# A change to a kernel

A Trainium2 kernel in Tile. Each change is traced through the code before it is run; then its result is given, and at the end why.

## The inputs

From the reference program:

~~~python
kernel_name = 'mk_macaron_d1_jaxref_r8_32f7de'
~~~

The reference program's inputs, by name, type and shape:

~~~text
L0_attn_x: float32 [8, 512, 128]
L0_attn_q_w: float32 [128, 128]
L0_attn_q_b: float32 [128]
L0_attn_kv_w: float32 [128, 256]
L0_attn_kv_b: float32 [256]
L0_attn_o_w: float32 [128, 128]
L0_attn_o_b: float32 [128]
L0_ffn_ln_gamma: float32 [128]
L0_ffn_ln_beta: float32 [128]
L0_ffn_abel_w: float32 [128, 128]
L0_ffn_abel_b: float32 [128]
L0_ffn_moe_gate_w: float32 [128, 8]
L0_ffn_moe_gate_b: float32 [8]
L0_ffn_ew1: float32 [8, 128, 256]
L0_ffn_eb1: float32 [8, 256]
L0_ffn_ew2: float32 [8, 256, 128]
L0_ffn_eb2: float32 [8, 128]
L0_ffn_gens: float32 [3, 128, 128]
L0_ffn_gc_w: float32 [256, 1]
L0_ffn_gc_b: float32 [1]
~~~

## The kernel

This version passes the check below.

~~~python
from contextlib import ExitStack
import concourse.bass as bass
import concourse.tile as tile
from concourse import mybir
from concourse.masks import make_identity
from concourse._compat import with_exitstack
F32 = mybir.dt.float32
AF = mybir.ActivationFunctionType
ALU = mybir.AluOpType
AX = mybir.AxisListType
PSUM = bass.MemoryType.PSUM
DRAM = bass.MemoryType.DRAM
P = 128
NB, S = 8, 512
TT = S // P
NH, HD = 16, 8
NG, GH = 4, 4
NE = 8
NHH = 2
NROT = 3
EPS = 1e-5
NEG = -1.0e30
SQUARINGS = 20
TAYLOR = 8
R_KEY, R_QUERY, R_MAX, R_ALL = 8, 9, 10, 32
C_GAMMA, C_BETA, C_ABEL, C_GCA, C_GCM = 0, 1, 2, 3, 4
C_QB, C_KB, C_EB1, N_COLS = 5, 9, 13, 29
W_GATE, W_VB, W_OB, W_GCB, N_ROWS = 0, 8, 136, 264, 265
@with_exitstack
def tile_macaron(
    ctx: ExitStack,
    tc: tile.TileContext,
    x: bass.AP,
    qk_w: bass.AP,
    v_w: bass.AP,
    o_w: bass.AP,
    cols: bass.AP,
    rows: bass.AP,
    gate_w: bass.AP,
    abel_w: bass.AP,
    ew1: bass.AP,
    ew2: bass.AP,
    eb2: bass.AP,
    gens: bass.AP,
    alibi_q: bass.AP,
    alibi_k: bass.AP,
    rank: bass.AP,
    out: bass.AP,
):
    nc = tc.nc
    V, A, G, T = nc.vector, nc.scalar, nc.gpsimd, nc.tensor
    const = ctx.enter_context(tc.tile_pool(name="const", bufs=1))
    stat = ctx.enter_context(tc.tile_pool(name="stat", bufs=2))
    xs = [const.tile([P, TT, P], F32, name=f"x{b}", tag=f"x{b}") for b in range(NB)]
    def load_x(b):
        nc.sync.dma_start(out=xs[b], in_=x[b].rearrange("(t p) d -> p t d", p=P))
    def load(shape, src, name):
        t = const.tile(shape, F32, name=name, tag=name)
        nc.sync.dma_start(out=t, in_=src)
        return t
    load_x(0)
    load_x(1)
    cs = load([P, N_COLS], cols, "cs")
    rw = load([P, N_ROWS], rows.partition_broadcast(P), "rw")
    rk = load([P, NE], rank.partition_broadcast(P), "rk")
    gw = load([P, NE], gate_w, "gw")
    aw = load([P, P], abel_w, "aw")
    e2b = load([NE, P], eb2, "e2b")
    gn = load([P, NROT, P], gens.rearrange("n p d -> p n d"), "gn")
    w1 = load([P, NE, NHH * P], ew1.rearrange("e d h -> d e h"), "w1")
    w2 = load([P, NE * NHH, P], ew2.rearrange("e (c p) d -> p (e c) d", p=P), "w2")
    for b in range(2, NB):
        load_x(b)
    qkw = load([P, 2, NG, P], qk_w, "qkw")
    vw = load([P, P], v_w, "vw")
    ow = load([P, P], o_w, "ow")
    aq = load([P, S], alibi_q, "aq")
    ak = load([P, NG, S], alibi_k, "ak")
    ident = const.tile([P, P], F32, name="ident", tag="ident")
    make_identity(nc, ident)
    eps_c = const.tile([P, 1], F32, name="eps_c", tag="eps_c")
    G.memset(eps_c, EPS)
    eye2 = const.tile([P, 2, P], F32, name="eye2", tag="eye2")
    for i in range(2):
        G.tensor_copy(eye2[:, i, :], ident)
    mask_q = const.tile([P, S], F32, name="mask_q", tag="mask_q")
    G.memset(mask_q, 0.0)
    G.affine_select(
        out=mask_q[:, S - P :], in_=mask_q[:, S - P :], pattern=[[-1, P]],
        compare_op=ALU.is_ge, fill=NEG, base=0, channel_multiplier=1,
    )
    mask_k = const.tile([P, 2, P], F32, name="mask_k", tag="mask_k")
    G.memset(mask_k, 0.0)
    for i in range(2):
        G.affine_select(
            out=mask_k[:, i, :], in_=mask_k[:, i, :], pattern=[[1, P]],
            compare_op=ALU.is_ge, fill=NEG, base=0, channel_multiplier=-1,
        )
    gc_b = const.tile([P, 2, P], F32, name="gc_b", tag="gc_b")
    G.memset(gc_b, 1.0)
    for i, c in enumerate((C_GCA, C_GCM)):
        G.tensor_scalar(
            gc_b[:, i, :], gc_b[:, i, :], cs[:, c : c + 1], None, ALU.mult
        )
    half_gcb = const.tile([P, 1], F32, name="half_gcb", tag="half_gcb")
    V.tensor_scalar(half_gcb, rw[:, W_GCB : W_GCB + 1], 0.5, None, ALU.mult)
    rot = const.tile([P, P], F32, name="rot", tag="rot")
    def layer_norm(src, dst, name):
        n = len(src)
        st = stat.tile([P, n * TT, 6], F32, name=f"st{name}", tag=f"st{n}")
        mv = stat.tile([P, n * TT, 2], F32, name=f"mv{name}", tag=f"mv{n}")
        rs = stat.tile([P, n * TT], F32, name=f"rs{name}", tag=f"rs{n}")
        for i in range(n):
            for t in range(TT):
                V.bn_stats(st[:, i * TT + t, :], src[i][:, t, :])
        for t in range(n * TT):
            V.bn_aggr(mv[:, t, :], st[:, t, :])
        A.activation(rs, mv[:, :, 1], AF.Sqrt, bias=eps_c)
        V.reciprocal(rs, rs)
        for i in range(n):
            for t in range(TT):
                j = i * TT + t
                V.tensor_scalar(
                    dst[i][:, t, :], src[i][:, t, :], mv[:, j, 0:1], rs[:, j : j + 1],
                    ALU.subtract, ALU.mult,
                )
    def rotation_steps(work, psum):
        b = [work.tile([P, 2, P], F32, name=f"rb{i}", tag=f"rb{i}", bufs=1) for i in range(NROT)]
        cur = [None] * NROT
        for i in range(NROT):
            V.tensor_scalar(b[i][:, 0, :], gn[:, i, :], 0.5**SQUARINGS, None, ALU.mult)
            pt = psum.tile([P, 2, P], F32, name=f"rt{i}", tag="misc")
            T.transpose(pt[:, 0, :], b[i][:, 0, :], ident)
            V.tensor_copy(b[i][:, 1, :], pt[:, 0, :])
            cur[i] = work.tile([P, 2, P], F32, name=f"rc{i}", tag=f"rc{i}")
            V.scalar_tensor_tensor(
                cur[i], b[i], 1.0 / TAYLOR, eye2, ALU.mult, ALU.add
            )
        yield
        def product(left, right, name):
            pp = psum.tile([P, 2, P], F32, name=name, tag="misc")
            for j in range(2):
                T.matmul(pp[:, j, :], left[:, 1 - j, :], right[:, j, :], start=True, stop=True)
            return pp
        for k in range(TAYLOR - 1, -SQUARINGS, -1):
            for i in range(NROT):
                old = cur[i]
                new = work.tile([P, 2, P], F32, name=f"rc{i}_{k}", tag=f"rc{i}")
                if k > 0:
                    pp = product(b[i], old, f"rp{i}_{k}")
                else:
                    pp = product(old, old, f"rp{i}_{k}")
                if k > 1:
                    V.scalar_tensor_tensor(new, pp, 1.0 / k, eye2, ALU.mult, ALU.add)
                elif k == 1:
                    V.tensor_copy(new, pp)
                else:
                    V.scalar_tensor_tensor(new, old, 2.0, pp, ALU.mult, ALU.add)
                cur[i] = new
            yield
        full = []
        for i in range(NROT):
            f = work.tile([P, 2, P], F32, name=f"rf{i}", tag=f"rc{i}")
            V.tensor_add(f, cur[i], eye2)
            full.append(f)
        acc = full[NROT - 1][:, 0, :]
        for i in range(NROT - 2, -1, -1):
            pp = psum.tile([P, P], F32, name=f"rr{i}", tag="misc")
            T.matmul(pp, full[i][:, 1, :], acc, start=True, stop=True)
            acc = rot if i == 0 else work.tile([P, P], F32, name=f"ra{i}", tag=f"ra{i}", bufs=1)
            V.tensor_copy(acc, pp)
            yield
    def feed_forward(n, last):
        with ExitStack() as ph:
            keep = ph.enter_context(tc.tile_pool(name=f"f{n}keep", bufs=4))
            two = ph.enter_context(tc.tile_pool(name=f"f{n}two", bufs=2))
            hid = ph.enter_context(tc.tile_pool(name=f"f{n}hid", bufs=5))
            route = ph.enter_context(tc.tile_pool(name=f"f{n}route", bufs=2))
            dram = ph.enter_context(tc.tile_pool(name=f"f{n}dram", bufs=4, space=DRAM))
            ps_h = ph.enter_context(tc.tile_pool(name=f"f{n}psh", bufs=3, space=PSUM))
            ps_m = ph.enter_context(tc.tile_pool(name=f"f{n}psm", bufs=2, space=PSUM))
            ps_x = ph.enter_context(tc.tile_pool(name=f"f{n}psx", bufs=3, space=PSUM))
            made = {}
            def prepare(p):
                bs = (2 * p, 2 * p + 1)
                nt = 2 * TT
                x1 = [keep.tile([P, TT, P], F32, name=f"x1_{n}_{b}", tag="x1") for b in bs]
                xh = [two.tile([P, TT, P], F32, name=f"xh_{n}_{b}", tag="xh") for b in bs]
                layer_norm([xs[b] for b in bs], x1, f"a{n}_{p}")
                layer_norm(x1, xh, f"b{n}_{p}")
                xT = []
                pl = ps_x.tile([P, nt, NE], F32, name=f"pl{n}_{p}", tag="misc")
                for i, b in enumerate(bs):
                    pt = ps_x.tile([P, TT, P], F32, name=f"pt{n}_{b}", tag="misc")
                    for t in range(TT):
                        T.transpose(pt[:, t, :], xh[i][:, t, :], ident)
                    xt = keep.tile([P, S], F32, name=f"xT{n}_{b}", tag="xT")
                    V.tensor_scalar(
                        xt, pt.rearrange("p t q -> p (t q)"),
                        cs[:, C_GAMMA : C_GAMMA + 1], cs[:, C_BETA : C_BETA + 1],
                        ALU.mult, ALU.add,
                    )
                    xT.append(xt)
                for i in range(2):
                    for t in range(TT):
                        T.matmul(
                            pl[:, i * TT + t, :], xT[i][:, t * P : (t + 1) * P], gw,
                            start=True, stop=True,
                        )
                def r3(name):
                    return route.tile([P, nt, NE], F32, name=f"{name}{n}_{p}", tag=name)
                def r2(name):
                    return route.tile([P, nt], F32, name=f"{name}{n}_{p}", tag=name)
                def wide(ap):
                    return ap.unsqueeze(2).to_broadcast([P, nt, NE])
                rank_b = rk.unsqueeze(1).to_broadcast([P, nt, NE])
                lg = r3("lg")
                V.tensor_tensor(
                    lg, pl, rw[:, W_GATE : W_GATE + NE].unsqueeze(1).to_broadcast([P, nt, NE]),
                    ALU.add,
                )
                def pick(lg, k):
                    top, hot, first = r2(f"top{k}"), r3(f"hot{k}"), r2(f"first{k}")
                    V.tensor_reduce(top, lg, AX.X, ALU.max)
                    V.tensor_tensor(hot, lg, wide(top), ALU.is_equal)
                    V.tensor_tensor(hot, hot, rank_b, ALU.mult)
                    V.tensor_reduce(first, hot, AX.X, ALU.max)
                    V.tensor_tensor(hot, hot, wide(first), ALU.is_equal)
                    return top, hot
                top1, hot1 = pick(lg, 1)
                rest = r3("rest")
                V.scalar_tensor_tensor(rest, hot1, -3.0e38, lg, ALU.mult, ALU.add)
                top2, hot2 = pick(rest, 2)
                wa, wb = r2("wa"), r2("wb")
                V.tensor_sub(wb, top2, top1)
                A.activation(wb, wb, AF.Exp)
                V.tensor_scalar_add(wa, wb, 1.0)
                V.reciprocal(wa, wa)
                V.tensor_mul(wb, wb, wa)
                V.tensor_tensor(hot1, hot1, wide(wa), ALU.mult)
                V.tensor_tensor(hot2, hot2, wide(wb), ALU.mult)
                V.tensor_add(hot1, hot1, hot2)
                for i, b in enumerate(bs):
                    pw = ps_x.tile([NE, S], F32, name=f"pw{n}_{b}", tag="misc")
                    for t in range(TT):
                        T.transpose(pw[:, t * P : (t + 1) * P], hot1[:, i * TT + t, :], ident)
                    wT = keep.tile([NE, S], F32, name=f"wT{n}_{b}", tag="wT")
                    V.tensor_copy(wT, pw)
                    wd = dram.tile([NE, S], F32, name=f"wd{n}_{b}", tag="wd")
                    nc.sync.dma_start(out=wd, in_=wT)
                    wB = two.tile([P, NE, S], F32, name=f"wB{n}_{b}", tag="wB")
                    nc.sync.dma_start(out=wB, in_=wd.partition_broadcast(P))
                    made[b] = (x1[i], xT[i], wT, wB)
            def experts(b, between):
                x1, xT, wT, wB = made[b]
                macc = ps_m.tile([P, S], F32, name=f"macc{n}_{b}", tag="macc")
                abT = two.tile([P, S], F32, name=f"abT{n}_{b}", tag="abT")
                ahead = []
                def add(e, c, hs):
                    i = e * NHH + c
                    T.matmul(macc, w2[:, i, :], hs, start=(i == 0), stop=False)
                for s in range(NE * NHH + 1):
                    e, c = divmod(s - 1, NHH)
                    hp = ps_h.tile([P, S], F32, name=f"hp{n}_{b}_{s}", tag="hp")
                    if s == 0:
                        T.matmul(hp, aw, xT, start=True, stop=True)
                        A.activation(abT, hp, AF.Gelu, bias=cs[:, C_ABEL : C_ABEL + 1])
                        continue
                    T.matmul(hp, w1[:, e, c * P : (c + 1) * P], xT, start=True, stop=True)
                    hs = hid.tile([P, S], F32, name=f"hs{n}_{b}_{s}", tag="hs")
                    k = C_EB1 + s - 1
                    A.activation(hs, hp, AF.Gelu, bias=cs[:, k : k + 1])
                    V.tensor_mul(hs, hs, wB[:, e, :])
                    ahead.append((e, c, hs))
                    if len(ahead) > 3:
                        add(*ahead.pop(0))
                    between(s)
                for a in ahead:
                    add(*a)
                T.matmul(macc, e2b, wT, start=False, stop=True)
                mo = two.tile([P, S], F32, name=f"mo{n}_{b}", tag="mo")
                A.copy(mo, macc)
                return abT, mo
            def finish(b, abT, mo):
                x1 = made[b][0]
                pm = ps_x.tile([P, S], F32, name=f"pm{n}_{b}", tag="misc")
                T.matmul(pm, rot, mo, start=True, stop=True)
                moT = two.tile([P, S], F32, name=f"moT{n}_{b}", tag="moT")
                A.copy(moT, pm)
                pz = ps_x.tile([P, S], F32, name=f"pz{n}_{b}", tag="misc")
                T.matmul(pz, gc_b[:, 0, :], abT, start=True, stop=False)
                T.matmul(pz, gc_b[:, 1, :], moT, start=False, stop=True)
                gt = two.tile([P, S], F32, name=f"gt{n}_{b}", tag="gt")
                A.activation(gt, pz, AF.Tanh, bias=half_gcb, scale=0.5)
                G.tensor_sub(moT, moT, abT)
                V.scalar_tensor_tensor(gt, gt, 1.0, moT, ALU.add, ALU.mult)
                V.scalar_tensor_tensor(gt, gt, 0.5, abT, ALU.mult, ALU.add)
                po = ps_x.tile([P, TT, P], F32, name=f"po{n}_{b}", tag="misc")
                for t in range(TT):
                    T.transpose(po[:, t, :], gt[:, t * P : (t + 1) * P], ident)
                V.tensor_add(x1, x1, po)
                V.scalar_tensor_tensor(xs[b], x1, 0.5, xs[b], ALU.mult, ALU.add)
                if last:
                    nc.sync.dma_start(
                        out=out[b].rearrange("(t p) d -> p t d", p=P), in_=xs[b]
                    )
            prepare(0)
            steps = rotation_steps(two, ps_x) if n == 0 else iter(())
            waiting = None
            for b in range(NB):
                def between(s):
                    nonlocal waiting
                    if b == 0:
                        next(steps, None)
                        next(steps, None)
                    elif s == 4 and waiting is not None:
                        finish(*waiting)
                        waiting = None
                    if s == 6 and b % 2 == 0 and b + 2 < NB:
                        prepare(b // 2 + 1)
                waiting = (b, *experts(b, between))
                for _ in steps:
                    pass
            finish(*waiting)
    def attention():
        with ExitStack() as ph:
            once = ph.enter_context(tc.tile_pool(name="aonce", bufs=1))
            two = ph.enter_context(tc.tile_pool(name="atwo", bufs=2))
            prob = ph.enter_context(tc.tile_pool(name="aprob", bufs=12))
            ps_s = ph.enter_context(tc.tile_pool(name="apss", bufs=2, space=PSUM))
            ps_y = ph.enter_context(tc.tile_pool(name="apsy", bufs=2, space=PSUM))
            ps_x = ph.enter_context(tc.tile_pool(name="apsx", bufs=2, space=PSUM))
            scale = HD**-0.5
            V.tensor_scalar(qkw[:, 0, :, :], qkw[:, 0, :, :], scale, None, ALU.mult)
            V.tensor_scalar(
                cs[:, C_QB : C_QB + NG], cs[:, C_QB : C_QB + NG], scale, None, ALU.mult
            )
            vas = [once.tile([P, TT, NH, 32], F32, name=f"va{i}", tag=f"va{i}") for i in range(2)]
            mxs = [once.tile([P, TT, P], F32, name=f"mx{i}", tag=f"mx{i}") for i in range(2)]
            for t in vas:
                G.memset(t, 0.0)
                G.memset(t[:, :, :, HD : HD + 1], 1.0)
            for t in mxs:
                G.memset(t, 0.0)
            junk = once.tile([P, S], F32, name="junk", tag="junk")
            hTs = {}
            def prepare(p):
                bs = (2 * p, 2 * p + 1)
                xh = [two.tile([P, TT, P], F32, name=f"ah{b}", tag="ah") for b in bs]
                layer_norm([xs[b] for b in bs], xh, f"c{p}")
                for i, b in enumerate(bs):
                    pt = ps_x.tile([P, TT, P], F32, name=f"apt{b}", tag="misc")
                    for t in range(TT):
                        T.transpose(pt[:, t, :], xh[i][:, t, :], ident)
                    hT = two.tile([P, S], F32, name=f"hT{b}", tag="hT", bufs=4)
                    A.copy(hT, pt.rearrange("p t q -> p (t q)"))
                    hTs[b] = hT
                    G.tensor_tensor(
                        xs[b], xs[b],
                        rw[:, W_OB : W_OB + P].unsqueeze(1).to_broadcast([P, TT, P]), ALU.add,
                    )
            def strips(b, g, side, name):
                pp = ps_x.tile([P, S], F32, name=f"{name}p{b}_{g}", tag="misc")
                T.matmul(pp, qkw[:, side, g, :], hTs[b], start=True, stop=True)
                t = two.tile([P, S], F32, name=f"{name}{b}_{g}", tag=name)
                c = (C_QB, C_KB)[side] + g
                V.scalar_tensor_tensor(
                    t, pp, cs[:, c : c + 1], aq if side == 0 else ak[:, g, :], ALU.add, ALU.add
                )
                return t
            def values(b):
                va = vas[b % 2]
                pv = ps_x.tile([P, TT, P], F32, name=f"pv{b}", tag="misc")
                for t in range(TT):
                    T.matmul(
                        pv[:, t, :], hTs[b][:, t * P : (t + 1) * P], vw, start=True, stop=True
                    )
                for t in range(TT):
                    V.tensor_tensor(
                        va[:, t, :, 0:HD],
                        pv[:, t, :].rearrange("p (h d) -> p h d", d=HD),
                        rw[:, W_VB : W_VB + P].rearrange("p (h d) -> p h d", d=HD),
                        ALU.add,
                    )
                return va
            def scores(name):
                return [
                    ps_s.tile([P, 2, S], F32, name=f"{name}{j}", tag="sc") for j in range(2)
                ]
            def maxima(b, g):
                qT = strips(b, g, 0, "qT")
                kT = strips(b, g, 1, "kT")
                mx = mxs[g % 2]
                for i in range(TT):
                    n = (i + 1) * P
                    sc = scores(f"sa{b}_{g}_{i}_")
                    for j in range(GH):
                        r = slice(32 * j, 32 * j + R_ALL)
                        T.matmul(
                            sc[j // 2][:, j % 2, :n], qT[r, i * P : n], kT[r, :n],
                            start=True, stop=True,
                        )
                    for j in range(GH):
                        c = 32 * j + R_MAX
                        V.tensor_tensor_reduce(
                            junk[:, :n], sc[j // 2][:, j % 2, :n], mask_q[:, S - n :],
                            1.0, -3.0e38, ALU.add, ALU.max, mx[:, i, c : c + 1],
                        )
                pt = ps_x.tile([P, TT, P], F32, name=f"pm{b}_{g}", tag="misc")
                for i in range(TT):
                    T.transpose(pt[:, i, :], mx[:, i, :], ident)
                qm = two.tile([P, S], F32, name=f"qm{b}_{g}", tag="qm")
                V.tensor_sub(qm, qT, pt.rearrange("p t q -> p (t q)"))
                return kT, qm
            def weighted(b, g, va, kT, qm, ys):
                py = ps_y.tile([P, S], F32, name=f"py{b}_{g}", tag="py")
                for kt in range(TT):
                    q0 = kt * P
                    n = S - q0
                    sc = scores(f"sb{b}_{g}_{kt}_")
                    for j in range(GH):
                        r = slice(32 * j, 32 * j + R_ALL)
                        T.matmul(
                            sc[j // 2][:, j % 2, :n], kT[r, q0 : q0 + P], qm[r, q0:],
                            start=True, stop=True,
                        )
                    pr = []
                    for i in range(2):
                        V.tensor_tensor(sc[i][:, :, :P], sc[i][:, :, :P], mask_k, ALU.add)
                        t = prob.tile([P, 2, S], F32, name=f"pr{b}_{g}_{kt}_{i}", tag="pr")
                        A.activation(t[:, :, :n], sc[i][:, :, :n], AF.Exp)
                        pr.append(t)
                    for j in range(GH):
                        T.matmul(
                            py[32 * j : 32 * j + 32, q0:], va[:, kt, g * GH + j, :],
                            pr[j // 2][:, j % 2, :n], start=(kt == 0), stop=(kt == TT - 1),
                        )
                yT = two.tile([P, S], F32, name=f"yT{b}_{g}", tag="yT")
                A.copy(yT, py)
                pt = ps_x.tile([P, TT, GH, 32], F32, name=f"pyt{b}_{g}", tag="misc")
                for t in range(TT):
                    T.transpose(
                        pt[:, t, :, :].rearrange("p j r -> p (j r)"),
                        yT[:, t * P : (t + 1) * P], ident,
                    )
                rc = two.tile([P, TT, GH], F32, name=f"rc{b}_{g}", tag="rc")
                V.reciprocal(rc, pt[:, :, :, HD])
                V.tensor_tensor(
                    ys[:, :, g * GH : (g + 1) * GH, :], pt[:, :, :, 0:HD],
                    rc.unsqueeze(3).to_broadcast([P, TT, GH, HD]), ALU.mult,
                )
            def project(b, ys):
                pt = ps_x.tile([P, TT, P], F32, name=f"pyT{b}", tag="misc")
                for t in range(TT):
                    T.transpose(pt[:, t, :], ys[:, t, :, :].rearrange("p h d -> p (h d)"), ident)
                yT = two.tile([P, TT, P], F32, name=f"yo{b}", tag="yo")
                A.copy(yT, pt)
                po = ps_x.tile([P, TT, P], F32, name=f"apo{b}", tag="misc")
                for t in range(TT):
                    T.matmul(po[:, t, :], yT[:, t, :], ow, start=True, stop=True)
                V.tensor_add(xs[b], xs[b], po)
            prepare(0)
            pending = None
            for b in range(NB):
                va = values(b)
                ys = two.tile([P, TT, NH, HD], F32, name=f"ys{b}", tag="ys")
                for g in range(NG):
                    kq = maxima(b, g)
                    if pending is not None:
                        pending()
                    if g == 1 and b % 2 == 0 and b + 2 < NB:
                        prepare(b // 2 + 1)
                    def pending(b=b, g=g, va=va, kq=kq, ys=ys):
                        weighted(b, g, va, *kq, ys)
                        if g == NG - 1:
                            project(b, ys)
            pending()
    feed_forward(0, False)
    attention()
    feed_forward(1, True)
def kernel(**inputs):
    import numpy as _np
    import concourse.bacc as _bacc
    import concourse.tile as _tile
    from concourse import mybir as _mybir
    from concourse.bass_utils import run_bass_kernel_spmd as _run
    i = {k.removeprefix("L0_"): _np.asarray(v) for k, v in inputs.items()}
    f32 = _np.float32
    qk_w = _np.zeros((P, 2, NG, GH, 32), f32)
    qk_w[:, 0, :, :, :HD] = i["attn_q_w"].reshape(P, NG, GH, HD)
    qk_w[:, 1, :, :, :HD] = i["attn_kv_w"][:, :P].reshape(P, NG, GH, HD)
    qk_b = _np.zeros((GH, 32, 2, NG), f32)
    qk_b[:, :HD, 0] = i["attn_q_b"].reshape(NG, GH, HD).transpose(1, 2, 0)
    qk_b[:, :HD, 1] = i["attn_kv_b"][:P].reshape(NG, GH, HD).transpose(1, 2, 0)
    cols = _np.concatenate(
        [
            i["ffn_ln_gamma"][:, None],
            i["ffn_ln_beta"][:, None],
            i["ffn_abel_b"][:, None],
            i["ffn_gc_w"][:P],
            i["ffn_gc_w"][P:],
            qk_b.reshape(P, 2 * NG),
            i["ffn_eb1"].reshape(NE * NHH, P).T,
        ],
        axis=1,
    )
    rows = _np.concatenate(
        [i["ffn_moe_gate_b"], i["attn_kv_b"][P:], i["attn_o_b"], i["ffn_gc_b"]]
    )
    at = _np.arange(S, dtype=f32)
    slope = _np.arange(1, NH + 1, dtype=f32).reshape(NG, GH).T / f32(NH)
    alibi_q = _np.zeros((GH, 32, S), f32)
    alibi_q[:, R_KEY] = 1.0
    alibi_q[:, R_QUERY] = at
    alibi_k = _np.zeros((GH, 32, NG, S), f32)
    alibi_k[:, R_KEY] = slope[:, :, None] * at
    alibi_k[:, R_QUERY] = -slope[:, :, None]
    alibi_k[:, R_MAX] = 1.0
    rank = _np.arange(NE, 0, -1, dtype=f32)
    given = {
        "x": i["attn_x"],
        "qk_w": qk_w.reshape(P, 2, NG, P),
        "v_w": i["attn_kv_w"][:, P:],
        "o_w": i["attn_o_w"],
        "cols": cols,
        "rows": rows,
        "gate_w": i["ffn_moe_gate_w"],
        "abel_w": i["ffn_abel_w"],
        "ew1": i["ffn_ew1"],
        "ew2": i["ffn_ew2"],
        "eb2": i["ffn_eb2"],
        "gens": i["ffn_gens"],
        "alibi_q": alibi_q.reshape(P, S),
        "alibi_k": alibi_k.reshape(P, NG, S),
        "rank": rank,
    }
    nc = _bacc.Bacc("TRN2", target_bir_lowering=False, num_devices=1)
    arrays, args = {}, []
    for name, a in given.items():
        a = _np.ascontiguousarray(a)
        arrays[f"in_{name}_dram"] = a
        args.append(
            nc.dram_tensor(
                f"in_{name}_dram", a.shape, _mybir.dt.from_np(a.dtype), kind="ExternalInput"
            ).ap()
        )
    args.append(
        nc.dram_tensor("out_0_dram", (NB, S, P), _mybir.dt.float32, kind="ExternalOutput").ap()
    )
    with _tile.TileContext(nc) as tc:
        tile_macaron(tc, *args)
    r = _run(nc, [arrays], core_ids=[0])
    return r.results[0]["out_0_dram"]
~~~

## The check

Each version is built for the chip and then run in the instruction-level simulator with its race detector on. The run must end, and the outputs must be finite and agree with the reference within bounds. A version can fail by a data race, a semaphore race, a deadlock, NaN or inf, wrong values, a read of memory that it has not written, or a refusal by the build. The simulator fills memory that was never written with NaN and refuses most reads of bytes that still belong to an earlier tile. Tile gives a tile its slot at its first write; tiles of one tag take their slots in the order in which the code first writes them, while other ready work may be reordered; a deadlock over slots is found when the kernel is built.

## Change 1, to the kernel above

~~~diff
--- before.py
+++ after.py
@@ -5,6 +5,7 @@
 from concourse.masks import make_identity
 from concourse._compat import with_exitstack
 F32 = mybir.dt.float32
+BF16 = mybir.dt.bfloat16
 AF = mybir.ActivationFunctionType
 ALU = mybir.AluOpType
 AX = mybir.AxisListType
@@ -83,19 +84,14 @@
     eye2 = const.tile([P, 2, P], F32, name="eye2", tag="eye2")
     for i in range(2):
         G.tensor_copy(eye2[:, i, :], ident)
-    mask_q = const.tile([P, S], F32, name="mask_q", tag="mask_q")
+    mask_q = const.tile([P, P], BF16, name="mask_q", tag="mask_q")
     G.memset(mask_q, 0.0)
     G.affine_select(
-        out=mask_q[:, S - P :], in_=mask_q[:, S - P :], pattern=[[-1, P]],
+        out=mask_q, in_=mask_q, pattern=[[-1, P]],
         compare_op=ALU.is_ge, fill=NEG, base=0, channel_multiplier=1,
     )
-    mask_k = const.tile([P, 2, P], F32, name="mask_k", tag="mask_k")
-    G.memset(mask_k, 0.0)
-    for i in range(2):
-        G.affine_select(
-            out=mask_k[:, i, :], in_=mask_k[:, i, :], pattern=[[1, P]],
-            compare_op=ALU.is_ge, fill=NEG, base=0, channel_multiplier=-1,
-        )
+    ident_h = const.tile([P, P], BF16, name="ident_h", tag="ident_h")
+    G.tensor_copy(ident_h, ident)
     gc_b = const.tile([P, 2, P], F32, name="gc_b", tag="gc_b")
     G.memset(gc_b, 1.0)
     for i, c in enumerate((C_GCA, C_GCM)):
@@ -342,7 +338,6 @@
                 G.memset(t[:, :, :, HD : HD + 1], 1.0)
             for t in mxs:
                 G.memset(t, 0.0)
-            junk = once.tile([P, S], F32, name="junk", tag="junk")
             hTs = {}
             def prepare(p):
                 bs = (2 * p, 2 * p + 1)
@@ -401,10 +396,14 @@
                             start=True, stop=True,
                         )
                     for j in range(GH):
-                        c = 32 * j + R_MAX
-                        V.tensor_tensor_reduce(
-                            junk[:, :n], sc[j // 2][:, j % 2, :n], mask_q[:, S - n :],
-                            1.0, -3.0e38, ALU.add, ALU.max, mx[:, i, c : c + 1],
+                        T.matmul(
+                            sc[j // 2][:, j % 2, i * P : n], ident_h, mask_q,
+                            start=False, stop=True, skip_group_check=True,
+                        )
+                    cols = mx[:, i, :].rearrange("p (j r) -> p j r", r=32)
+                    for h in range(2):
+                        V.tensor_reduce(
+                            cols[:, 2 * h : 2 * h + 2, R_MAX], sc[h][:, :, :n], AX.X, ALU.max
                         )
                 pt = ps_x.tile([P, TT, P], F32, name=f"pm{b}_{g}", tag="misc")
                 for i in range(TT):
@@ -426,9 +425,12 @@
                         )
                     pr = []
                     for i in range(2):
-                        V.tensor_tensor(sc[i][:, :, :P], sc[i][:, :, :P], mask_k, ALU.add)
                         t = prob.tile([P, 2, S], F32, name=f"pr{b}_{g}_{kt}_{i}", tag="pr")
                         A.activation(t[:, :, :n], sc[i][:, :, :n], AF.Exp)
+                        G.affine_select(
+                            out=t[:, :, :P], in_=t[:, :, :P], pattern=[[0, 2], [1, P]],
+                            compare_op=ALU.is_ge, fill=0.0, base=0, channel_multiplier=-1,
+                        )
                         pr.append(t)
                     for j in range(GH):
                         T.matmul(
~~~

### Trace

1. The diff, hunk by hunk.
 - Header: adds `BF16`.
 - Constants: `mask_q` shrinks from [P, S] F32 to [P, P] BF16. `mask_k` goes. `ident_h` [P, P] BF16 is new, copied from `ident` on GpSimd.
 - `attention` setup: `junk` goes.
 - `maxima`: four `tensor_tensor_reduce` calls become four mask matmuls (`start=False`) into the `sc` banks and two `tensor_reduce` calls over [P, 2, n], written to strided columns of `mx`. A local `cols` appears.
 - `weighted`: the `mask_k` add on PSUM before `Exp` goes. A GpSimd `affine_select` with fill 0.0 on the prob tile comes after `Exp`.

2. Names and removed buffers. `mask_k` was read only in the removed line, and `junk` only in the removed reduction. `cols` is assigned in `maxima`, so it is local there; `maxima` and its callee `strips` read `cs` and never the outer `cols`. `ident_h` and `mask_q` are written at setup in full, [P, P] each, before any matmul reads them. SBUF use shrinks.

3. `mask_q` values. The pattern `[[-1, P]]` with `channel_multiplier=1` gives p - j >= 0 as the kept half, so key j > query p gets NEG. In bf16, -1.0e30 rounds to a nearby finite number. The product `ident_h.T @ mask_q` yields row q of the mask; the other 127 terms are 0 times a finite value. Nothing becomes NaN here.

4. Does the mask matmul add or overwrite? Tile `sc[j // 2]` is [P, 2, S] F32, 4 KiB per partition, two banks; index j % 2 selects a 2 KiB bank. The first matmul for j uses `start=True` on columns 0..n over all 128 partitions. As the Trainium skill states under PSUM, that clears the bank's bits and sets those of the written columns, and a later matmul without the flag adds where the bit is set. For i=0, the mask covers columns 0..128 of n=128; for i=2, 256..384 of n=384; for i=3, 384..512. All lie inside the columns just written. Each head has its own bank, so no second `start=True` intervenes. The sum is right.

5. Do those two writes collide across row tiles? The score matmul for j uses 32 rows at 32j; the mask matmul uses all 128 rows. The skill's PSUM page measures the error for two row tiles of one tiling mode. Here the second instruction occupies every row group, including those of the first, and the TensorE page has MATMULs start and complete in program order. The printed facts show no overlap of the two.

6. Reductions. `cols[:, 2 * h : 2 * h + 2, R_MAX]` is [P, 2] at columns 64h+10 and 64h+42, equal to the old 32j+10 for j=2h and 2h+1. The input `sc[h][:, :, :n]` reduced over the last axis gives [P, 2]. There is one PSUM tensor input, read by VectorE: legal. Tile orders the read after the four mask matmuls, since they write those tiles. The remaining `mx` columns stay zero. The row maximum is still the causal one.

7. `weighted`, geometry. In `t`, partition is key offset and the column is query offset. The `affine_select` value is q - p for each of two heads (`[[0, 2], [1, P]]`), kept when q >= p. That is the right triangle, on SBUF, legal for GpSimd, and it writes in place between `Exp` and the py matmuls; Tile sees both dependencies. The columns :P exist since n is 512, 384, 256, 128.

8. What does `Exp` now receive above the diagonal? Formerly -1e30 was added first, so exp gave 0. Now the raw score minus the causal maximum goes in. From the host code, `alibi_k[:, R_KEY] = slope * at` meets `alibi_q` 1.0, and `alibi_k[:, R_QUERY] = -slope` meets `at`: the bias is slope * (k - q). It is negative for allowed keys and positive for future ones. `slope` is `arange(1, 17) / 16`, up to 1.0.

9. Numbers. For head 15, kt=0, key 127, query 0: the bias is +127. The subtracted maximum for query 0 covers only key 0, with bias 0. The exponent is 127 plus the difference of two q·k products at head size 8 over layer-normed inputs. fp32 `exp` overflows past about 88.7. Head 10 (slope 11/16) reaches 87.3, and heads 11 to 15 reach 95.25 to 127. The q·k difference would have to be about -38 at every such corner of head 15 to avoid it; across eight samples, four key tiles and many pairs this is not plausible. So the `A.activation(t..., AF.Exp)` writes +inf.

10. Is the inf harmless? `affine_select` replaces the bad triangle with 0.0 by selection, so if nothing checks before it, the py matmul sees finite values and the output could still be right. The check names NaN or inf as a failure of the run, and the inf sits in an instruction's output, which the next GpSimd instruction reads. The Trainium skill does not say how the simulator treats an intermediate inf.

11. Correction to step 8's scope: only the first P columns of each tile hold q < k, since for later columns q >= q0 + 128 > k. Those stay at or below 0 up to rounding. The overflow is confined to the diagonal blocks, but it occurs in every one of the four kt trips for the steep heads, regardless of schedule.

12. Weighing. The PSUM accumulation, the reduce shapes, the names and the select triangle close. The one fault found is the exponent taken before masking, with future-key bias up to 127: infinity arises on the way on any schedule. The row-tile mix in step 5 is a smaller doubt. The forecast is a failure by a non-finite value at the first `Exp` of a steep head group (g=2 or 3), with a remaining chance of a pass if only the final output is inspected.

Verdict before the run: it produces NaN or inf (chance of passing: 31 in 100).

### Result

The version produced NaN or inf.

~~~text
NonfiniteError: dt.float32@sb0_2_0_1_2669_set:[[1024, 128], [1, 1024]]_acted has 43 nonfinite elements, 0.032806396484375%
~~~

## Trying a fix

Step 9 found it: `sb0_2_0_1` is batch 0, group 2, kt 0, tile 1: heads 10 and 11. Its 43 non-finite elements fit those heads' overflowing corner. The future keys must be masked before `Exp`; a matmul on `mask_q` keeps that off VectorE, making the later select redundant.

~~~diff
--- before.py
+++ after.py
@@ -424,12 +424,13 @@
                             start=True, stop=True,
                         )
+                    for j in range(GH):
+                        T.matmul(
+                            sc[j // 2][:, j % 2, :P], mask_q, ident_h,
+                            start=False, stop=True, skip_group_check=True,
+                        )
                     pr = []
                     for i in range(2):
                         t = prob.tile([P, 2, S], F32, name=f"pr{b}_{g}_{kt}_{i}", tag="pr")
                         A.activation(t[:, :, :n], sc[i][:, :, :n], AF.Exp)
-                        G.affine_select(
-                            out=t[:, :, :P], in_=t[:, :, :P], pattern=[[0, 2], [1, P]],
-                            compare_op=ALU.is_ge, fill=0.0, base=0, channel_multiplier=-1,
-                        )
                         pr.append(t)
                     for j in range(GH):
~~~

With `mask_q` stationary and `ident_h` moving, the product is the transposed mask: key p, query j gets about -1e30 where j < p, so `Exp` gives 0 there. Columns :P were just written in each bank, so the matmul adds. No tile or space is added. The remaining risk is the mix of 32-row and 128-row matmuls in one bank, which `maxima` already uses, and a later fault not yet reached. Chance of passing: 88 in 100.

The patched version passed the check.

The run confirms that the overflow is gone and that the result agrees; the patched version was not run on a chip. The patch cures the fault: future keys reach `Exp` near -1e30. It gives up the change's GpSimd `affine_select` after `Exp` and adds four TensorE matmuls per kt, while VectorE stays free of the mask add. `maxima` already masks before its reduction, so nothing else needed mending for this check.

## Why change 1 failed

The deciding rule, that a non-finite activation output is refused even if a later instruction would replace it, comes from the message read with the code; the overflow follows from the code. In the passing kernel the `V.tensor_tensor` add of `mask_k` stood before the same `Exp`.

On a chip (not run) the later fill, if a pure selection, would likely discard the infinities.

The trace in hindsight. The forecast was right. Steps 8 and 9 decided it: future keys reach `Exp` with a positive bias, and heads 11 to 15 can pass 88.7.

Step 10 left open whether an intermediate infinity counts; the message settles that it does, at the activation's output. Step 11's claim that all four kt trips overflow is shown by the run only for kt=0. Step 5's doubt about mixed row tiles concerns `maxima`, whose mix the patched version keeps and extends to `weighted`; it passes the simulator, which settles nothing for a chip.

To carry over. When a mask moves from before `Exp` to a fill after it, bound the exponent of the masked entries, since a maximum over allowed keys does not cap them and this checker inspects the `Exp` output itself.
